# A change to a kernel

A Trainium2 kernel in raw Bass. Each change is traced through the code before it is run; then its result is given, and at the end why.

## The inputs

From the reference program:

~~~python
kernel_name = 'mk_adj_ffn_d1_adj_r2_54eb05'
~~~

The reference program's inputs, by name, type and shape:

~~~text
x: float32 [1354, 256]
adj: float32 [1354, 1354]
L0_gnn_Wq: float32 [256, 2048]
L0_gnn_Wk: float32 [256, 2048]
L0_gnn_Wv: float32 [256, 2048]
L0_gnn_Wout: float32 [2048, 256]
L0_ffn_Wg: float32 [256, 8]
L0_ffn_bg: float32 [8]
L0_ffn_W1: float32 [8, 256, 1024]
L0_ffn_b1: float32 [8, 1024]
L0_ffn_W2: float32 [8, 1024, 256]
L0_ffn_b2: float32 [8, 256]
~~~

## The kernel

This version passes the check below. Parts that the changes do not touch are left out, as marked.

~~~python
from contextlib import ExitStack
import concourse.bass as bass
from concourse import mybir
ALU = mybir.AluOpType
ACT = mybir.ActivationFunctionType
AX = mybir.AxisListType
F32 = mybir.dt.float32
F16 = mybir.dt.float16
I32 = mybir.dt.int32
U32 = mybir.dt.uint32
P = 128
N = 1354
D = 256
H = 8
E = 8
FF = 1024
DT = D // P
FT = FF // P
T = (N + P - 1) // P
# ... lines 20 to 24 left out
BLOCKS = (2 * N + E * (P - 1)) // P
# ... lines 26 to 35 left out
XR, YR = 4, 4
QUADS = (BLOCKS - 1) // 4
GROUPS = 15
EPS = 1e-5
# ... lines 40 to 42 left out
S_V = 2.0 ** 8
# ... lines 44 to 47 left out
S_ACC = S_V
# ... lines 49 to 52 left out
assert BLOCKS == 4 * QUADS + 1 and PG[2][1] == 4
MASKED = -1.0e6
FLOOR = 1.5 * 2.0 ** 30
EARLY = 6
BATCHES = ((0, 3), (3, EARLY), (EARLY, 8), (8, T - 1), (T - 1, T))
# ... lines 58 to 65 left out
def build(nc, x, xp, adj, Wq, Wk, Wv, Wout, Wg, bg, W1, b1, W2, b2, out, w_split, yn_rows):
    with ExitStack() as ctx:
# ... lines 68 to 140 left out
        w1_or_yn = f.take(2 * 2048 + XR * 2 * D, F16)
        w1_lo = w1_or_yn[:, 0:2 * 2048].rearrange("p (j f n) -> p j f n", j=2, f=DT)
        last_hT = w1_lo[:, 1, :, :].rearrange("p f n -> p (f n)").rearrange("p (s f n) -> p s f n", s=2, f=FT)
        xb = w1_or_yn[:, 2 * 2048:].rearrange("p (j n) -> p j n", j=XR)
# ... lines 145 to 154 left out
        we = f.take(E * 8192, F16).rearrange("p (e n) -> p e n", e=E)
        w1_s = [we[:, :, 2048 * s:2048 * (s + 1)].rearrange("p e (f n) -> p e f n", f=DT) for s in range(2)]
        w2_s = [we[:, :, 4096 + 2048 * s:4096 + 2048 * (s + 1)].rearrange("p e (f n) -> p e f n", f=FT)
# ... lines 158 to 162 left out
        xT = f.take(2 * 2 * D, F16).rearrange("p (r s f n) -> p r s f n", r=2, s=2, f=DT)
        block_hot = f.take(2 * T * BLOCKS, F16).rearrange("p (k t j) -> p k t j", k=2, t=T)
        block_id = f.take(2 * T * BLOCKS, F16).rearrange("p (k t j) -> p k t j", k=2, t=T)
# ... lines 166 to 176 left out
        jb_i = f.take(BLOCKS + 1, I32)
        jb_f = f.take(BLOCKS + 1, F16)
# ... lines 179 to 201 left out
        block_gate = f.take(2 * 2 * T * BLOCKS, F16).rearrange("p (s k t j) -> p s k t j", s=2, k=2, t=T)
        spare = f.take(BLOCKS, F32)
        token = f.take(BLOCKS, U32)
        slot_gate = f.take(BLOCKS, F32)
        jcmp = f.take((BLOCKS + 1) * E, F32).rearrange("p (j e) -> p j e", e=E)
        jexp = f.take(BLOCKS + 1, F32)
# ... lines 208 to 219 left out
        GLOG = ((0, 3, 7), (3, EARLY, 4), (EARLY, T - 1, 7), (T - 1, T, 4))
# ... lines 221 to 224 left out
        token_ps, gate_ps = ps[:, 4, 0:BLOCKS], ps[:, 5, 0:BLOCKS]
        names = """jexp_step base_step place_step rows_step gate_step ends_step newton2_step newton_step consts_ready x_tail_zero xp_loaded x_loaded b1_loaded xmean_set half_set xvar_done guess_done rstd_done
# ... lines 227 to 232 left out
            yn_early yn_late yn_out ynsp_hi ynsp_lo ynT_done ynT_ready gate_in wg_hi wg_lo gates_done glog_ready top8_ready idx_ready idxf_ready gap_ready expgap_ready
# ... lines 234 to 238 left out
            base_scale_ready base_bias_ready base_ready base_stored b2_loaded experts_ready ex_T ex_x ex_w ex_h gelu_done ex_h_hi ex_h_lo ex_o
# ... lines 240 to 243 left out
        x_in = [sem(f"x_in{r}") for r in range(XR)]
        x_turned = [sem(f"x_turned{r}") for r in range(2)]
        expert_loaded = [sem(f"expert_loaded{e}") for e in range(E)]
# ... lines 247 to 291 left out
        def _(sp):
# ... lines 293 to 358 left out
                    sp.dma_start(acc[:, 0:T - 1, :], xp[0:(T - 1) * P, :].rearrange("(t p) d -> p t d", p=P)).then_inc(s["xp_loaded"], 16)
                    sp.wait_ge(s["x_tail_zero"], 1)
                    sp.dma_start(acc[0:TAIL, T - 1, :], xp[(T - 1) * P:N, :]).then_inc(s["xp_loaded"], 16)
                    sp.wait_ge(s["w_lo"], ROOM)
                sp.dma_start(bias[:, a:b, :], adj[a * P:b * P, :].rearrange("(t p) n -> p t n", p=P)).then_inc(adj_in[k], 16)
            sp.wait_ge(s["tail_zero"], 1)
            sp.dma_start(bias[0:TAIL, T - 1, :], adj[(T - 1) * P:N, :]).then_inc(adj_in[3], 16)
            sp.wait_ge(s["prob_pad"], 1)
            piece = 0
            for h in range(H - 1):
                for t in range(T):
                    turn(h, t)
                    if t == 7:
                        rows_turn(h + 1)
                    if t == 8 and h < H - 2:
                        rows_in(h + 2)
                    if t == 5 and h > 0:
                        expert_piece(piece)
                        piece += 1
                wout(h + 1)
                for _ in range(min(4, 4 * E - piece)):
                    expert_piece(piece)
                    piece += 1
            assert piece == 4 * E
            def expert_in(e):
                sp.dma_start(we[:, e, :].rearrange("p (k n) -> p k n", k=4), w_split[e * P:(e + 1) * P, :, :]).then_inc(expert_loaded[e], 16)
            def experts_in(es):
                for e in es:
                    sp.wait_ge(expert_loaded[e], 16)
                    sp.sem_inc(s["experts_ready"], 1)
            h = H - 1
            def row_turn(t):
                sp.wait_ge(s["ynsp_lo"], t + 1)
                sp.dma_start_transpose(ynT[:, t, :, :, :].rearrange("p s f n -> p (s f) n"),
                                       ynsp[:, t, :, :].rearrange("p s d -> p (s d)")).then_inc(y_turned[t // 3], 16)
            sp.wait_ge(s["proj_done"], GROUPS * h + 12)
            for t in range(T):
                turn(h, t)
                if t == 0:
                    sp.wait_ge(s["logits_done"], T * h + 1)
                    expert_in(0)
                if t == 2:
                    sp.wait_ge(s["piece_stored"], 16 * 4 * E)
                    sp.dma_start(wg_sb, Wg.rearrange("(f p) e -> p f e", p=P)).then_inc(s["gate_in"], 16)
                    sp.dma_start(bgbc, bg.partition_broadcast(P)).then_inc(s["gate_in"], 16)
                    sp.dma_start(b2bc, b2.partition_broadcast(P)).then_inc(s["b2_loaded"], 16)
                if t == 6:
                    row_turn(0)
                if t == 7:
                    row_turn(1)
                    row_turn(2)
# ... lines 410 to 442 stand in the diff
            gp = nc.gpsimd
            gp.memset(ident[:], 0.0).then_inc(s["consts_ready"], 1)
            pool.wait_ge(s["consts_ready"], 1)
            gp.affine_select(out=ident[:], in_=ident[:], compare_op=ALU.not_equal, fill=1.0, base=0,
                             pattern=[[-1, P]], channel_multiplier=1).then_inc(s["consts_ready"], 1)
            pool.wait_ge(s["consts_ready"], 2)
            gp.tensor_scalar(ident16[:], ident[:], 1.0, None, ALU.mult).then_inc(s["consts_ready"], 1)
            gp.memset(wscale[:], S_W).then_inc(s["consts_ready"], 1)
            gp.memset(zero[:], 0.0).then_inc(s["consts_ready"], 1)
            def rows_guess(h):
                pool.wait_ge(s["xvar_done"], h + 1)
                gp.tensor_tensor(xrstd[:], xvar[:], minus_half[:, 0:2], ALU.pow).then_inc(s["guess_done"], 1)
            gp.memset(minus_half[:], -0.5).then_inc(s["half_set"], 1)
            pool.wait_ge(s["half_set"], 1)
            gp.memset(prow[:, 1, N + REST:NP], 0.0).then_inc(s["prob_pad"], 1)
            gp.memset(qT[:, :, :, N:QW], 0.0).then_inc(s["pads_ready"], 1)
            gp.memset(vT[:, :, :, N:QW], 0.0).then_inc(s["pads_ready"], 1)
            rows_guess(0)
            pool.wait_ge(s["w_lo"], ROOM)
            gp.memset(bias[:, T - 1, :], 0.0).then_inc(s["tail_zero"], 1)
            rows_guess(1)
            pool.wait_ge(s["masks_ready"], T)
            pool.wait_ge(s["consts_ready"], 5)
            gp.memset(pool_credit[:], 0.0).then_inc(s["stage_free"], 2)
            def split_piece(n):
                e, q = n // 4, n % 4
                src = stage[:, q % 2, :]
                pool.wait_ge(s[f"piece_loaded{q % 2}"], 16 * (n // 2) + 16)
                gp.tensor_tensor(src, src, wscale[:].to_broadcast([P, 1024]), ALU.mult).then_inc(s["piece_scaled"], 1)
                pool.wait_ge(s["piece_scaled"], n + 1)
                gp.tensor_tensor(split_out[:, 0, :], src, zero[:].to_broadcast([P, 1024]), ALU.add).then_inc(s["piece_hi"], 1)
                pool.wait_ge(s["piece_hi"], n + 1)
                gp.tensor_tensor(split_out[:, 1, :], src, split_out[:, 0, :], ALU.subtract).then_inc(s["stage_free"], 1)
                pool.wait_ge(s["stage_free"], n + 3)
                a, c = 2 * (q // 2), (q % 2) * 1024
                gp.dma_start(w_split[e * P:(e + 1) * P, a:a + 2, c:c + 1024], split_out).then_inc(s["piece_stored"], 16)
                pool.wait_ge(s["piece_stored"], 16 * n + 16)
            piece = 0
            for h in range(H - 1):
                if h > 0:
                    rows_guess(h + 1)
                    split_piece(piece)
                    piece += 1
                for _ in range(min(4, 4 * E - piece)):
                    split_piece(piece)
                    piece += 1
            assert piece == 4 * E
            pool.wait_ge(s["piece_stored"], 16 * 4 * E)
            gp.iota(iota_i, pattern=[[1, P]], base=0, channel_multiplier=0).then_inc(s["route_ints"], 1)
            gp.iota(jb_i, pattern=[[P, BLOCKS + 1]], base=0, channel_multiplier=0).then_inc(s["route_ints"], 1)
            gp.iota(ids_i[:, 0:T], pattern=[[P, T]], base=1, channel_multiplier=1).then_inc(s["route_ints"], 1)
# ... lines 494 to 510 left out
            for n, (a, b) in enumerate(((0, 3), (3, EARLY))):
# ... lines 512 to 514 left out
            for t in range(T):
                pool.wait_ge(s["ynsp_lo"], t + 1)
                rows = ynsp[:, t, :, :].rearrange("p s d -> p (s d)")
                gp.dma_start(yn_rows[t * P:(t + 1) * P, :], rows).then_inc(s["yn_out"], 16)
                if t == 0:
                    gp.dma_start(yn_rows[NP:N + P, :], rows[0:N + P - NP, :]).then_inc(s["yn_out"], 16)
            def gather(j):
                gp.indirect_dma_start(xb[:, j % XR, :], None, yn_rows[:, :],
                                      bass.IndirectOffsetOnAxis(ap=token[:, j:j + 1], axis=0)).then_inc(x_in[j % XR], 16)
            pool.wait_ge(s["spare_ready"], 2)
            pool.wait_ge(s["yn_out"], 16 * (T + 1))
            for j in range(XR):
                gather(j)
            for j in range(BLOCKS):
                if j + XR < BLOCKS:
                    if j < 2:
                        pool.wait_ge(s["ex_T"], j + 1)
                    else:
                        pool.wait_ge(x_turned[j % 2], 16 * (j // 2))
                    pool.wait_ge(x_in[j % XR], 16 * (j // XR + 1))
                    gather(j + XR)
# ... lines 536 to 543 left out
        def _(act):
            A = nc.scalar
            def copy(dst, src, scale):
                return A.activation(dst, src, ACT.Copy, scale=scale)
# ... lines 548 to 561 left out
            def probs(h, t):
# ... lines 563 to 566 left out
                A.activation(prob[:, 0:N], logits, ACT.Exp, bias=shift[:], scale=1.0 / HALF,
                             accum_out=col(sums, t)).then_inc(s["exp_done"], 1)
            def probs_hi(h, t):
# ... lines 570 to 578 left out
                A.activation(prow[:, 0, 0:N], prob[:, 0:N], act_to, scale=scale)
                A.activation(prow[:, 0, N:NP], prob[:, NP - P:N - REST], act_to, scale=scale).then_inc(s["p_hi"], 1)
# ... lines 581 to 588 left out
            def row_scaled(t):
# ... lines 590 to 592 left out
                A.activation(yn[:, t % 2, :], acc[:, t, :], ACT.Identity, bias=col(rbias, t), scale=col(rstd, t)).then_inc(s["yn_early"], 1)
            def row_hi(t):
                act.wait_ge(s["rbias_ready"], batch_of(t))
                A.activation(ynsp[:, t, 0, :], acc[:, t, :], ACT.Identity, bias=col(rbias, t), scale=col(rstd, t)).then_inc(s["ynsp_hi"], 1)
            def row_base(t):
                act.wait_ge(s["base_scale_ready"], batch_of(t))
                act.wait_ge(s["base_bias_ready"], batch_of(t))
                if t < T - 1:
                    act.wait_ge(s["yn_early"], t + 1)
                else:
                    act.wait_ge(s["yn_late"], 1)
                act.wait_ge(s["ynsp_hi"], t + 1)
                A.activation(acc[:, t, :], acc[:, t, :], ACT.Identity, bias=col(base_bias, t), scale=col(base_scale, t)).then_inc(s["base_ready"], 1)
            def row_T_out(t):
                act.wait_ge(s["ynT_done"], t - EARLY + 1)
                if t >= 8:
                    act.wait_ge(s["gates_done"], t - 7)
                copy(ynT[:, t % 8, :, :, :].rearrange("p s f n -> p (s f n)"), ynT_ps[t - EARLY], 1.0).then_inc(s["ynT_ready"], 1)
            def root(n, a, b):
                act.wait_ge(s["var2_done"], n)
                A.activation(std[:, a:b], std[:, a:b], ACT.Sqrt, scale=1.0 / (S_X * S_X)).then_inc(s["std2_done"], 1)
            def head(h, first=False, last=False):
# ... lines 615 to 620 left out
                        weights_hi(range(k + 3, k + 5))
                act.wait_ge(s["wo_loaded"], 16 * h + 16)
                copy(wo_s[:, 0, :, :], wo_in, S_W).then_inc(s["wo_hi"], 1)
                for k in range(8, 12):
                    group(h, k)
                group(h, 12)
                probs(h, 0)
                for k in range(13, GROUPS):
                    group(h, k)
                probs_hi(h, 0)
                for t in range(1, T if last else T - 1):
                    probs(h, t)
                    probs_hi(h, t)
                    if first and t == 2:
                        act.wait_ge(s["xp_loaded"], 32)
                        copy(acc[:, :, :], acc[:, :, :], S_ACC).then_inc(s["acc_done"], 1)
                    if t == 6 and not last:
                        rows_hi(h + 1)
                    if last and t == 6:
                        act.wait_ge(s["gate_in"], 32)
                        copy(wg_s[:, 0, :, :], wg_sb, S_W).then_inc(s["wg_hi"], 1)
                    if last and t == 6:
                        for k in range(3):
                            row_scaled(k)
                            row_hi(k)
                    if last and t == 8:
                        for k in range(3):
                            row_base(k)
                    if last and t == 9:
                        for k in range(3, EARLY - 1):
                            row_scaled(k)
                            row_hi(k)
            act.wait_ge(s["consts_ready"], 5)
            A.activation(act_dummy[:, 0:1], zero[:], ACT.Exp)
            weights_hi(range(2))
            rows_hi(0)
            weights_hi(range(2, 4))
            head(0, first=True)
            for h in range(1, H - 1):
                head(h)
            head(H - 1, last=True)
            row_scaled(EARLY - 1)
            row_hi(EARLY - 1)
            A.activation(act_dummy[:, 1:2], zero[:], ACT.Sqrt)
            root(3, 6, 8)
            for t in range(6, 8):
                row_scaled(t)
                row_hi(t)
            for t in range(3, EARLY):
                row_base(t)
            root(4, 8, 10)
# ... lines 672 to 685 stand in the diff
            act.wait_ge(s["gap_ready"], 1)
            A.activation(expgap, gap, ACT.Exp).then_inc(s["expgap_ready"], 1)
            A.activation(act_dummy[:, 2:3], zero[:], ACT.Gelu)
            def gelu(j, e):
                for ft in range(FT):
                    if ft % 4 == 0:
                        act.wait_ge(s["ex_h"], 2 * j + ft // 4 + 1)
                        act.wait_ge(s["ex_h_lo"], 2 * j + ft // 4 + 1)
                    last = A.activation(hid[:, ft * P:(ft + 1) * P], flat[:, 512 * H_BANK + ft * P:512 * H_BANK + (ft + 1) * P],
# ... lines 695 to 702 stand in the diff
                for u in range(4):
# ... lines 704 to 709 stand in the diff
            def row_stats(tag, t):
                return V.bn_stats(stats[:, t, :], acc[:, t, :]).then_inc(s["stats%s_done" % tag], 1)
            def row_vars(tag, a, b, eps):
                dve.wait_ge(s["stats%s_done" % tag], b)
                for t in range(a, b):
                    V.bn_aggr(meanvar[:, t, :], stats[:, t, :]).then_inc(s["meanvar%s_done" % tag], 1)
                dve.wait_ge(s["meanvar%s_done" % tag], b)
                V.tensor_scalar(std[:, a:b], meanvar[:, a:b, 1], eps, None, ALU.add).then_inc(s["var%s_done" % tag], 1)
            def rows_var(h):
                dve.wait_ge(s["x_loaded"], 32 * (h + 1))
                for t, k in HROWS:
                    V.bn_stats(xstats[0:k, t, :], xh[0:k, t, :]).then_inc(s["rows_step"], 1)
                dve.wait_ge(s["rows_step"], 4 * h + 2)
                for t, k in HROWS:
                    V.bn_aggr(xmeanvar[0:k, t, :], xstats[0:k, t, :]).then_inc(s["rows_step"], 1)
                dve.wait_ge(s["rows_step"], 4 * h + 4)
                V.tensor_scalar(xvar[:], xmeanvar[:, :, 1], EPS, None, ALU.add).then_inc(s["xvar_done"], 1)
            def rows_scale(h):
                dve.wait_ge(s["xvar_done"], h + 1)
                dve.wait_ge(s["guess_done"], h + 1)
                V.tensor_tensor(xhalf[:], xrstd[:], xrstd[:], ALU.mult).then_inc(s["newton_step"], 1)
                dve.wait_ge(s["newton_step"], 3 * h + 1)
                V.tensor_tensor(xhalf[:], xhalf[:], xvar[:], ALU.mult).then_inc(s["newton_step"], 1)
                dve.wait_ge(s["newton_step"], 3 * h + 2)
                V.tensor_scalar(xhalf[:], xhalf[:], -0.5, 1.5, ALU.mult, ALU.add).then_inc(s["newton_step"], 1)
                dve.wait_ge(s["newton_step"], 3 * h + 3)
                V.tensor_tensor(xrstd[:], xrstd[:], xhalf[:], ALU.mult).then_inc(s["rstd_done"], 1)
            def rows_normal(h):
                dve.wait_ge(s["rstd_done"], h + 1)
                for t, k in HROWS:
                    V.tensor_scalar(xh[0:k, t, :], xh[0:k, t, :], xmeanvar[0:k, t, 0:1], xrstd[0:k, t:t + 1], ALU.subtract, ALU.mult
                                    ).then_inc(s["xn_ready"], 1)
            def rows_lo(h):
                dve.wait_ge(s["xT_hi"], h + 1)
                if h > 0:
                    for t, k in XS_ROWS:
                        last = V.scalar_tensor_tensor(xsp[0:k, t, 1, :], xh[0:k, t, :], S_X, xsp[0:k, t, 0, :], ALU.mult, ALU.subtract)
                    last.then_inc(s["xs_lo"], 1)
                    return
                V.scalar_tensor_tensor(xnT[:, 1, :, 0:HR], xT_ps, S_X, xnT[:, 0, :, 0:HR], ALU.mult, ALU.subtract).then_inc(s["xT_lo"], 1)
            V.memset(xh[32:64, 1, :], 0.0).then_inc(s["xmean_set"], 1)
            V.memset(accT[:], 0.0).then_inc(s["xmean_set"], 1)
            V.memset(xmeanvar[:], 1.0).then_inc(s["xmean_set"], 1)
            V.memset(acc[:, T - 1, :], 0.0).then_inc(s["x_tail_zero"], 1)
            dve.wait_ge(s["xmean_set"], 3)
            rows_var(0)
            rows_scale(0)
            rows_normal(0)
            def weights_lo(chunks):
                for c in chunks:
                    dve.wait_ge(s["w_hi"], c + 1)
# ... lines 761 to 800 left out
            def gather_rows(h, t):
                i = h * T + t
                V.reciprocal(recip[:], col(sums, t)).then_inc(s["recip_ready"], 1)
                n = h * (T - 2) + t + 1
                dve.wait_ge(s["recip_ready"], n)
                V.tensor_scalar(norm[:], col(rowmax, t), 0.5 * HALF * MASKED, recip[:], ALU.is_gt, ALU.mult).then_inc(s["norm_ready"], 1)
                dve.wait_ge(s["norm_ready"], n)
                dve.wait_ge(s["av_done"], i + 1)
                if i == 0:
                    dve.wait_ge(s["acc_done"], 1)
                V.scalar_tensor_tensor(acc[:, t, :], ps[:, (LAST_O_BANK[t] if h == H - 1 else O_BANK[t % 2]), 0:D], norm[:], acc[:, t, :], ALU.mult, ALU.add).then_inc(s["acc_done"], 1)
            def mask_part(t):
                dve.wait_ge(adj_in[[a <= t < b for a, b in ADJ].index(True)], 16)
                if t == 0:
                    dve.wait_ge(s["w_lo"], 12)
                if t >= 2:
                    dve.wait_ge(s["masks_ready"], t - 1)
                V.tensor_scalar(masked[t % 2], bias[:, t, :], 0.0, S_LOGIT * MASKED, ALU.is_equal, ALU.mult).then_inc(s["masks_made"], 1)
                dve.wait_ge(s["masks_made"], t + 1)
                V.scalar_tensor_tensor(bias[:, t, :], bias[:, t, :], S_LOGIT / HALF, masked[t % 2], ALU.mult, ALU.add).then_inc(s["masks_ready"], 1)
# ... lines 821 to 836 left out
            def ln_base(n, a, b):
                V.tensor_scalar(base_scale[:, a:b], rstd[:, a:b], 1.0 / S_X, 1.0 / S_ACC, ALU.mult, ALU.add).then_inc(s["base_scale_ready"], 1)
# ... lines 839 to 865 left out
                dve.wait_ge(s["idxf_ready"], n)
                for k in range(2):
                    V.tensor_tensor(one[:, k, a:b, :], iota_f[:, 0:E].unsqueeze(1).to_broadcast([P, b - a, E]),
                                    idxf[:, a:b, k:k + 1].to_broadcast([P, b - a, E]), ALU.is_equal).then_inc(s["onehot_ready"], 1)
                dve.wait_ge(s["onehot_ready"], 2 * n)
                V.tensor_tensor(chosen[:, a:b, :], one[:, 0, a:b, :], one[:, 1, a:b, :], ALU.add).then_inc(s["chosen_ready"], 1)
            def place(n, a, b, ranks):
                dve.wait_ge(s["rank_done"], n)
                V.tensor_tensor(pick[:, :, a:b, :], one[:, :, a:b, :], ranks.unsqueeze(1).to_broadcast([P, 2, b - a, E]), ALU.mult).then_inc(s["place_step"], 1)
                dve.wait_ge(s["place_step"], 2 * n - 1)
                V.tensor_reduce(rankp[:, :, a:b], pick[:, :, a:b, :], AX.X, ALU.add).then_inc(s["place_step"], 1)
                dve.wait_ge(s["place_step"], 2 * n)
                V.tensor_scalar(floor[:, :, a:b], rankp[:, :, a:b], 0.5 - P // 2, FLOOR, ALU.add, ALU.add).then_inc(s["floor_ready"], 1)
                dve.wait_ge(s["floor_ready"], n)
                V.tensor_scalar(block_e[:, :, a:b], floor[:, :, a:b], FLOOR, None, ALU.subtract).then_inc(s["block_e_ready"], 1)
                V.scalar_tensor_tensor(neg_row[:, :, a:b], floor[:, :, a:b], FLOOR, rankp[:, :, a:b], ALU.subtract, ALU.subtract).then_inc(s["neg_row_ready"], 1)
            def rows_hot(n, k, a, b):
                dve.wait_ge(s["neg_row_ready"], n)
                for t in range(a, b):
                    V.tensor_scalar(row_hot[:, k, t, :], iota_n, neg_row[:, k, t:t + 1], None, ALU.is_equal).then_inc(s["row_hot_ready"], 1)
            def group(h, k):
                dve.wait_ge(s["proj_hi"], GROUPS * h + k + 1)
                hi, src, scale = group_io(k, 0)
                lo, _, _ = group_io(k, 1)
                if k == GROUPS - 1:
                    V.scalar_tensor_tensor(vo_low, src[:, 3, :], scale, hi[:, 3, :], ALU.mult, ALU.subtract)
                    hi, lo, src = hi[:, 0:3, :], lo[:, 0:3, :], src[:, 0:3, :]
                V.scalar_tensor_tensor(lo, src, scale, hi, ALU.mult, ALU.subtract).then_inc(s["proj_lo"], 1)
            def stats2(t):
                dve.wait_ge(s["acc_done"], T * (H - 1) + t + 2)
                row_stats("2", t)
            def head(h, first=False, last=False):
                group(h, 0)
                group(h, 1)
                if not first:
                    gather_rows(h - 1, T - 3)
                else:
                    weights_lo(range(4, 6))
                group(h, 2)
                group(h, 3)
                if not first:
                    probs_lo(h - 1, T - 1)
                else:
                    weights_lo(range(6, 8))
                    dve.wait_ge(s["b1_done"], 1)
                    V.tensor_copy(b1T[:], ps[:, 6, 0:E * FT]).then_inc(s["b1_ready"], 1)
                group(h, 4)
                group(h, 5)
                if first:
                    weights_lo(range(8, 10))
                group(h, 6)
# ... lines 917 to 945 stand in the diff
                        row_lo(3 * (t // 3) - 6)
                        row_lo(3 * (t // 3) - 5)
                    if t == 3 and not last:
                        rows_var(h + 1)
                    if t == 5 and not last:
                        rows_scale(h + 1)
                        rows_normal(h + 1)
                    if t >= LAG:
                        gather_rows(h, t - LAG)
                        if last:
                            stats2(t - LAG)
                    if not last and t >= T - 2:
                        pair_scale(h, t)
                    if last and t == 6:
                        fold_pair()
                    if last and t in (6, 9):
                        n = t // 3 - 1
                        ln_newton(n, 3 * n - 3, 3 * n)
                        ln_bias(n, 3 * n - 3, 3 * n)
                        ln_base(n, 3 * n - 3, 3 * n)
                    if last and t == 7:
                        row_lo(2)
                    if t == 7 and not last:
                        rows_lo(h + 1)
                    if last and t == 8:
                        dve.wait_ge(s["wg_hi"], 1)
                        V.scalar_tensor_tensor(wg_s[:, 1, :, :], wg_sb, S_W, wg_s[:, 0, :, :], ALU.mult, ALU.subtract).then_inc(s["wg_lo"], 1)
                if last:
                    row_vars("2", 6, 8, EPS * S_ACC * S_ACC)
                    gather_rows(h, T - 3)
                    stats2(T - 3)
                    probs_lo(h, T - 1)
                    row_lo(EARLY - 1)
                    ln_root(3, 6, 8)
                    ln_bias(3, 6, 8)
                    top_two(0)
                    row_lo(6)
                    row_lo(7)
                    gather_rows(h, T - 2)
                    stats2(T - 2)
                    row_vars("2", 8, 10, EPS * S_ACC * S_ACC)
# ... lines 987 to 998 stand in the diff
                    top_two(1)
                    row_lo(T - 1)
                    top_two(2)
                    choose(1, 0, T - 1)
                    ln_base(5, T - 1, T)
                    top_two(3)
                    choose(2, T - 1, T)
            V.memset(dve_credit[:, 0:1], 0.0).then_inc(s["wo_free"], 1)
            weights_lo(range(2))
            rows_lo(0)
            weights_lo(range(2, 4))
            head(0, first=True)
            for h in range(1, H - 1):
                head(h)
            head(H - 1, last=True)
            place(1, 0, T - 1, rank)
            place(2, T - 1, T, rank_last[:, 0:1, :])
            V.tensor_scalar(padc, rank_last[:, 1, :], P // 2 - 0.5, FLOOR, ALU.add, ALU.add).then_inc(s["ends_step"], 1)
            dve.wait_ge(s["ends_step"], 1)
            V.tensor_scalar(padf, padc, FLOOR, None, ALU.subtract).then_inc(s["ends_step"], 1)
            dve.wait_ge(s["ends_step"], 2)
            V.tensor_tensor_scan(ends, onesr, padf, 0.0, ALU.mult, ALU.add).then_inc(s["ends_step"], 1)
            dve.wait_ge(s["ends_step"], 3)
            V.tensor_tensor(base, ends, padf, ALU.subtract).then_inc(s["ends_step"], 1)
            dve.wait_ge(s["ends_step"], 4)
            dve.wait_ge(s["place_step"], 4)
            V.tensor_tensor(pick, one, base.unsqueeze(1).unsqueeze(1).to_broadcast([P, 2, T, E]), ALU.mult).then_inc(s["base_step"], 1)
            dve.wait_ge(s["base_step"], 1)
            V.tensor_reduce(basep, pick, AX.X, ALU.add).then_inc(s["base_step"], 1)
            dve.wait_ge(s["base_step"], 2)
            dve.wait_ge(s["block_e_ready"], 2)
            V.tensor_tensor(blockf, basep, block_e, ALU.add).then_inc(s["blockf_ready"], 1)
            dve.wait_ge(s["blockf_ready"], 1)
            for k in range(2):
                V.tensor_tensor(block_hot[:, k, :, :], jb_f[:, 0:BLOCKS].unsqueeze(1).to_broadcast([P, T, BLOCKS]),
                                blockf[:, k, :].unsqueeze(2).to_broadcast([P, T, BLOCKS]), ALU.is_equal).then_inc(s["block_hot_ready"], 1)
                dve.wait_ge(s["block_hot_ready"], k + 1)
                V.tensor_tensor(block_id[:, k, :, :], block_hot[:, k, :, :], ids[:, 0:T].unsqueeze(2).to_broadcast([P, T, BLOCKS]),
                                ALU.mult).then_inc(s["block_id_ready"], 1)
            for k in range(2):
                rows_hot(2, k, 0, T)
            V.tensor_tensor(gap, top8[:, :, 1], top8[:, :, 0], ALU.subtract).then_inc(s["gap_ready"], 1)
            dve.wait_ge(s["token_done"], 1)
            V.scalar_tensor_tensor(spare, token_ps, 0.0, ids[:, T:T + 1].to_broadcast([P, BLOCKS]), ALU.is_equal, ALU.mult
                                   ).then_inc(s["spare_ready"], 1)
            dve.wait_ge(s["spare_ready"], 1)
            V.scalar_tensor_tensor(token, token_ps, -1.0, spare, ALU.add, ALU.add).then_inc(s["spare_ready"], 1)
            V.tensor_tensor(jcmp[0:1, :, :], jb_f[0:1, :].unsqueeze(2).to_broadcast([1, BLOCKS + 1, E]),
                            ends[0:1, :].unsqueeze(1).to_broadcast([1, BLOCKS + 1, E]), ALU.is_ge).then_inc(s["jexp_step"], 1)
            dve.wait_ge(s["jexp_step"], 1)
# ... lines 1049 to 1052 left out
            word = jexp[0:1, 5:BLOCKS + 1:4]
# ... lines 1054 to 1073 left out
            def x_parts(j):
                dve.wait_ge(s["ex_T"], j + 1)
                V.tensor_copy(xT[:, j, :, :, :].rearrange("p s f n -> p (s f n)"), xt_bank).then_inc(s["ex_x"], 1)
            def w1_low(j, place, e):
                dve.wait_ge(s["experts_ready"], e + 1)
# ... lines 1079 to 1096 left out
            def quad(i, first=False, last=False):
                nonlocal ahead
                e = ahead
                for u in range(4):
# ... lines 1101 to 1103 left out
                    if not (last and u == 3):
                        dve.wait_ge(s["ex_h"], 2 * j)
# ... lines 1106 to 1117 left out
            dve.wait_ge(s["yn_out"], 16 * (T + 1))
            w1_low(0, 0, e[0])
            x_parts(0)
            for a in range(2):
                for k in range(2):
                    V.tensor_tensor(block_gate[:, a, k, :, :], block_hot[:, k, :, :],
                                    gate_s[:, a, k, :].unsqueeze(2).to_broadcast([P, T, BLOCKS]), ALU.mult).then_inc(s["block_gate_ready"], 1)
# ... lines 1125 to 1136 left out
        def _(pe):
# ... lines 1138 to 1226 left out
            def gates(t):
                if t < EARLY:
                    pe.wait_ge(y_turned[t // 3], 48)
                else:
                    pe.wait_ge(s["ynT_ready"], t - EARLY + 1)
# ... lines 1232 to 1242 left out
            def row_T(t):
                pe.wait_ge(s["ynsp_lo"], t + 1)
                if t == T - 1:
                    pe.wait_ge(s["ynT_ready"], 1)
                else:
                    pe.wait_ge(s["logits_done"], T * H)
                for q in range(2 * DT):
                    last = M.transpose(ynT_ps[t - EARLY][:, q * P:(q + 1) * P], ynsp[:, t, q // DT, (q % DT) * P:(q % DT + 1) * P], ident16[:])
                last.then_inc(s["ynT_done"], 1)
# ... lines 1252 to 1261 left out
                last.then_inc(s["av_hi_done"], 2)
                pe.wait_ge(s["turned_lo"], 16 * (i + 2))
                for half in range(2):
                    for c in range(T):
                        k, part = (P, 0) if c < T - 1 else (TAIL + REST, 1)
                        last = M.matmul(outs[half], vo[0:k, part, c, half * P:(half + 1) * P], pairT[0:k, 1 - place, c, 0:PAIRED],
                                        start=False, stop=c == T - 1)
                last.then_inc(s["av_done"], 2)
            def pair_turned():
                pe.wait_ge(s["logits_done"], T * (H - 1) + 7)
                for half in range(2):
                    cols = accT[:, half, :]
                    M.transpose(fold_ps[:, half * P:(half + 1) * P], cols[:, 0:P], ident[:])
                    last = M.transpose(fold_ps[0:TAIL, D + half * P:D + (half + 1) * P], cols[:, P:PAIRED], ident[:])
                last.then_inc(s["fold_done"], 1)
            def head(h, first=False):
                if not first:
                    project(h, 0)
                    project(h, 1)
                    attend(h - 1, T - 3)
                project(h, 2, first)
                project(h, 3, first)
                if first:
                    pe.wait_ge(s["b1_loaded"], 16)
                    M.transpose(ps[:, 6, 0:E * FT], b1rows, ident[0:E * FT, 0:E * FT]).then_inc(s["b1_done"], 1)
                project(h, 4, first)
                project(h, 5, first)
                for k in range(6, 9):
                    project(h, k, first)
                if not first:
                    attend_pair(h - 1)
                for k in range(9, 12):
                    project(h, k, first)
                scores(h, 0)
                for k in range(12, 15):
                    project_out(h, k)
                for t in range(1, T):
                    scores(h, t)
                    if t >= LAG:
                        attend(h, t - LAG)
                    if h == H - 1 and t == 6:
                        pair_turned()
            project(0, 0, True)
            pe.wait_ge(s["pads_ready"], 2)
            project(0, 1, True)
            head(0, first=True)
            for h in range(1, H):
                head(h)
            attend(H - 1, T - 3)
            pe.wait_ge(s["wg_lo"], 1)
            for t in range(3):
# ... lines 1313 to 1324 stand in the diff
            gates(10)
            pe.wait_ge(s["route_consts"], 9)
            pe.wait_ge(s["chosen_ready"], 1)
            pe.wait_ge(s["acc_done"], T * H)
            M.matmul(rank, ones, chosen[:, T:T + 1, :].to_broadcast([P, T - 1, E]), start=True, stop=False)
            for t in range(T - 2):
                M.matmul(rank[:, t + 1:T - 1, :], ones, chosen[:, t:t + 1, :].to_broadcast([P, T - 2 - t, E]),
                         start=False, stop=False, skip_group_check=True)
            M.matmul(rank, tri, chosen[:, 0:T - 1, :], start=False, stop=True).then_inc(s["rank_done"], 1)
            pe.wait_ge(s["ynT_ready"], 4)
            for t in range(T - 1):
                M.matmul(rank_last, ones, chosen[:, t:t + 1, :].to_broadcast([P, 2, E]), start=t == 0, stop=False)
            pe.wait_ge(s["chosen_ready"], 2)
            M.matmul(rank_last[:, 0:1, :], tri, chosen[:, T - 1:T, :], start=False, stop=False, skip_group_check=True)
            M.matmul(rank_last[:, 1:2, :], ones[0:TAIL, :], chosen[0:TAIL, T - 1:T, :], start=False, stop=False, skip_group_check=True)
            M.matmul(rank_last, ones, chosen[:, T:T + 1, :].to_broadcast([P, 2, E]), start=False, stop=True).then_inc(s["rank_done"], 1)
            for k in range(2):
                pe.wait_ge(s["block_id_ready"], k + 1)
                for t in range(T):
                    pe.wait_ge(s["row_hot_ready"], T * k + t + 1)
                    last = M.matmul(token_ps, row_hot[:, k, t, :], block_id[:, k, t, :], start=k == 0 and t == 0, stop=k == 1 and t == T - 1)
            last.then_inc(s["token_done"], 1)
            def block_T(j):
                pe.wait_ge(x_in[j], 16)
                if j > 0:
                    pe.wait_ge(s["ex_x"], j)
                for q in range(2 * DT):
                    last = M.transpose(xt_bank[:, q * P:(q + 1) * P], xb[:, j, q * P:(q + 1) * P], ident16[:])
                last.then_inc(s["ex_T"], 1)
            def w1_part(e, place, a, k, ft):
                if a == 1:
                    return w1_lo[:, place, k, ft * P:(ft + 1) * P]
                return w1_s[a][:, bass.ds(e, 1), k, ft * P:(ft + 1) * P].rearrange("p e n -> p (e n)")
            def block_H(j, e, place, first=False):
                pe.wait_ge(s["experts_ready"], e + 1)
                if j < 2:
                    pe.wait_ge(s["ex_x"], j + 1)
                else:
                    pe.wait_ge(x_turned[j % 2], 16 * (j // 2))
                pe.wait_ge(s["ex_w"], j + 1)
                for half in range(2):
                    if not first:
                        pe.wait_ge(s["gelu_done"], 2 * j - 1 + half)
                    for ft in range(4 * half, 4 * half + 4):
                        for k in range(DT):
                            last = three(flat[:, 512 * H_BANK + ft * P:512 * H_BANK + (ft + 1) * P],
                                         lambda a: w1_part(e, place, a, k, ft),
                                         lambda b: xT[:, j % 2, b, k, :], k == 0, k == DT - 1)
                    last.then_inc(s["ex_h"], 1)
            def block_O(j, e, first=False, last=False):
                if not first and not last:
# ... lines 1376 to 1439 left out
~~~

## The check

Each version is built for the chip and then run in the instruction-level simulator with its race detector on. The run must end, and the outputs must be finite and agree with the reference within bounds. A version can fail by a data race, a semaphore race, a deadlock, NaN or inf, wrong values, a read of memory that it has not written, or a refusal by the build. The simulator fills memory that was never written with NaN and refuses most reads of bytes that still belong to an earlier tile.

## Change 1, to the kernel above

~~~diff
--- before.py
+++ after.py
@@ -410,33 +410,21 @@
             for k in range(3, EARLY):
                 row_turn(k)
             sp.wait_ge(s["logits_done"], T * H)
-            for e in range(1, 5):
+            for e in range(1, 3):
                 expert_in(e)
+            sp.wait_ge(s["yn_out"], 16 * (T + 1))
+            expert_in(3)
             experts_in(range(3))
             sp.wait_ge(s["base_ready"], T)
             for rows, view in token_rows(out, acc[:, :, :]):
                 sp.dma_start(rows, view).then_inc(s["base_stored"], 16)
-            def x_turn(j):
-                sp.wait_ge(x_in[j % XR], 16 * (j // XR + 1))
-                sp.wait_ge(s["ex_h"], 2 * (j - 1))
-                sp.dma_start_transpose(xT[:, j % 2, :, :, :].rearrange("p s f n -> p (s f) n"), xb[:, j % XR, :]).then_inc(x_turned[j % 2], 16)
-            for j in range(2):
-                sp.wait_ge(x_in[j], 16)
             sp.wait_ge(s["av_done"], T * H)
-            expert_in(5)
-            experts_in((3,))
-            x_turn(2)
-            expert_in(6)
-            experts_in((4,))
-            x_turn(3)
-            expert_in(7)
-            experts_in((5,))
-            x_turn(4)
-            experts_in((6,))
-            x_turn(5)
-            experts_in((7,))
-            for j in range(6, BLOCKS):
-                x_turn(j)
+            experts_in((3, 4))
+            for e in range(5, E):
+                for k in range(4):
+                    sp.dma_start(we[:, e, 2048 * k:2048 * (k + 1)], w_split[e * P:(e + 1) * P, k, :]).then_inc(expert_loaded[e], 16)
+                    sp.wait_ge(expert_loaded[e], 16 * (k + 1))
+                sp.sem_inc(s["experts_ready"], 1)
             sp.wait_ge(s["mixed"], 16 * BLOCKS)
         @block.gpsimd
         def _(pool):
@@ -672,14 +660,13 @@
             for t in range(8, 10):
                 row_scaled(t)
                 row_hi(t)
-            row_base(6)
+            root(5, 10, 11)
             row_T_out(6)
             row_T_out(7)
-            root(5, 10, 11)
-            row_T_out(8)
             row_hi(10)
-            row_T_out(9)
-            row_T_out(10)
+            for t in range(8, T):
+                row_T_out(t)
+            row_base(6)
             for t in range(7, T):
                 row_base(t)
             A.activation(act_dummy[:, 1:2], zero[:], ACT.Exp)
@@ -695,8 +682,13 @@
                                         ACT.Gelu, bias=b1T[:, bass.ds(e * FT + ft, 1)], scale=1.0 / (S_X * S_W))
                     if ft % 4 == 3:
                         last.then_inc(s["gelu_done"], 1)
+            def x_turn(j):
+                act.wait_ge(x_in[j % XR], 16 * (j // XR + 1))
+                act.wait_ge(s["ex_h"], 2 * (j - 1))
+                A.dma_start_transpose(xT[:, j % 2, :, :, :].rearrange("p s f n -> p (s f) n"), xb[:, j % XR, :]).then_inc(x_turned[j % 2], 16)
             act.wait_ge(s["block_expert_ready"], 1)
             gelu(0, experts_of(A, 0)[0])
+            x_turn(2)
             ahead = experts_of(A, 0)
             for i in range(QUADS):
                 e = ahead
@@ -704,6 +696,8 @@
                     if u == 2 and i < QUADS - 1:
                         ahead = experts_of(A, i + 1)
                     gelu(4 * i + u + 1, e[u + 1])
+                    if 4 * i + u + 3 < BLOCKS:
+                        x_turn(4 * i + u + 3)
         @block.vector
         def _(dve):
             V = nc.vector
@@ -917,29 +911,28 @@
                 group(h, 7)
                 if first:
                     weights_lo(range(10, 12))
-                    mask_part(0)
                 dve.wait_ge(s["wo_hi"], h + 1)
                 V.scalar_tensor_tensor(wo_s[:, 1, :, :], wo_in, S_W, wo_s[:, 0, :, :], ALU.mult, ALU.subtract).then_inc(s["wo_free"], 1)
                 if not first:
                     gather_pair(h - 1)
                 for k in range(8, 12):
                     group(h, k)
-                    if first and k == 9:
-                        mask_part(1)
+                if first:
+                    mask_part(0)
                 row_logits(h, 0)
                 row_shift(h, 0)
                 for k in range(12, GROUPS):
                     group(h, k)
                 if first:
-                    mask_part(2)
+                    mask_part(1)
                 probs_lo(h, 0)
                 for t in range(1, T):
                     row_logits(h, t)
                     row_shift(h, t)
                     if t >= 2:
                         probs_lo(h, t - 1)
-                    if first and t + 2 < T:
-                        mask_part(t + 2)
+                    if first and t + 1 < T:
+                        mask_part(t + 1)
                     if last and t in (6, 9):
                         row_vars("2", t - 6, t - 3, EPS * S_ACC * S_ACC)
                     if last and t in (7, 10):
@@ -987,12 +980,12 @@
                     ln_base(3, 6, 8)
                     ln_root(4, 8, 10)
                     ln_bias(4, 8, 10)
+                    gather_rows(h, T - 1)
+                    stats2(T - 1)
+                    row_vars("2", T - 1, T, EPS * S_ACC * S_ACC)
                     row_lo(8)
                     row_lo(9)
                     ln_base(4, 8, 10)
-                    gather_rows(h, T - 1)
-                    stats2(T - 1)
-                    row_vars("2", T - 1, T, EPS * S_ACC * S_ACC)
                     ln_root(5, T - 1, T)
                     ln_bias(5, T - 1, T)
                     row_scaled(T - 1)
@@ -1313,12 +1306,10 @@
                 gates(t)
             attend(H - 1, T - 2)
             attend(H - 1, T - 1)
-            row_T(6)
-            row_T(7)
+            for t in range(EARLY, T - 1):
+                row_T(t)
             for t in range(3, EARLY):
                 gates(t)
-            row_T(8)
-            row_T(9)
             for t in range(EARLY, T - 1):
                 gates(t)
             row_T(10)
~~~

### Trace

1. The hunks, in diff order:
   - SP tail: experts 1 and 2 are loaded, then a wait on `yn_out`, then expert 3. The `x_turn` calls leave SP. One `experts_in` call covers experts 3 and 4. Experts 5 to 7 arrive in four pieces each. This touches `we`, `expert_loaded`, `experts_ready`, `x_turned` and `x_in`.
   - ACT normalisation tail: `root(5, 10, 11)` comes earlier, `row_T_out(8..10)` follows `row_hi(10)`, and `row_base(6)` comes later.
   - ACT expert part: `x_turn` is defined here and issued from the ACT queue, touching `xT`, `xb` and `x_turned`.
   - DVE head: `mask_part` shifts by one (`bias`, `masked`, `masks_ready`).
   - DVE tail: `gather_rows(h, T - 1)`, its stats and its vars come before `row_lo(8)`.
   - PE: `row_T(6..9)` come before `gates(3..5)`.

2. Constants: N = 1354 gives T = 11. BLOCKS = (2708 + 8 * 127) // 128 = 3724 // 128 = 29, so QUADS = 7. The wait on `yn_out` is 16 * 12 = 192.

3. SP `yn_out` wait. Pool issues 11 row DMAs plus one extra at t == 0, so 12 * 16 = 192 arrives. Each needs `ynsp_lo >= t + 1`, with the last needing 11. Could those depend on SP work placed after the wait? `row_lo(10)` needs `row_hi(10)` and DVE order. The SP transposes feeding `gates(0..5)` are `row_turn(0..5)`, all issued before the wait. Nothing printed in that chain needs `base_stored` or a later expert, so this wait is met.

4. Expert loads, counted one expert at a time. `expert_in(0)` is issued in the last head at t == 0. The old tail gave `range(1, 5)` = 1, 2, 3, 4, then `expert_in(5)`, `expert_in(6)` and `expert_in(7)`: eight loads with expert 0. The new tail gives `range(1, 3)` = 1, 2, then `expert_in(3)`, then `for e in range(5, E)` = 5, 6, 7. With expert 0 that is 0, 1, 2, 3, 5, 6, 7. Expert 4 is not among them.

5. Is expert 4 awaited? `experts_in((3, 4))` runs `sp.wait_ge(expert_loaded[e], 16)` for e = 3, then e = 4. The semaphores are separate: `expert_loaded = [sem(f"expert_loaded{e}") for e in range(E)]`. For e = 3 the 16 come from `expert_in(3)`, and `experts_ready` goes to 4. For e = 4 an increment of `expert_loaded[4]` is required.

6. Could another line supply it? The only printed increments of that list are inside `expert_in(e)` and in the new piece loop, whose e starts at 5. Both hunk headers begin at line 410, so nothing above this hunk was added or removed, and SP lines from 359 to the hunk are printed. The old code already loaded expert 4 from the removed `range(1, 5)` and waited for exactly 16. A second hidden load would have written the same `we` slice twice. The hunks that follow add no `expert_loaded` increment. So `expert_loaded[4]` stays at 0 and SP stops at that wait.

7. Consequence: SP never issues experts 5, 6 or 7, and `experts_ready` stops at 4. The DVE wait `experts_ready >= e + 1` in `w1_low` and the PE wait in `block_H` cannot be met once e is 4 or more. Even apart from them, SP never reaches `mixed`, so the run cannot end.

8. Piece loop: piece k waits for 16 * (k + 1) before piece k + 1 is issued, so no two DMAs in flight share the count. The slice is 2048 elements at 2048 * k of 8192, and the source `w_split[..., k, :]` is the same quarter as in `expert_in`. This part is sound but not reached.

9. `x_turn` on ACT: the first call is `x_turn(2)` after `gelu(0)`, then `x_turn(4i + u + 3)` after `gelu(4i + u + 1)`. Trips: i = 0, u = 0 gives 3; i = 3, u = 2 gives 17; i = 6, u = 1 gives 28; i = 6, u = 2 gives 29, which is excluded. All of 2..28 are covered once. `ex_h >= 2(j - 1)` means block j - 2 has been read from `xT[:, j % 2]`, and `gelu(j - 2)` already waited for the same count, so nothing new blocks there.

10. `x_in` counts: `x_turn(4)` waits for `x_in[0] >= 32`. Pool issues `gather(4)` only after `ex_T >= 1` and `x_in[0] >= 16`, so the two gathers are not in flight together. The removed SP waits for `x_in[0]` and `x_in[1]` protect no remaining SP access. `x_turn(6)` needs `gather(6)`, which needs `x_turned[0] >= 16` from `x_turn(2)`. No loop forms.

11. Transpose streams: the Trainium skill's DMA page says the plain DMA transpose may be issued from SP or ACT, and that two streams in flight together corrupt each other. SP's last transposes are `row_turn(3..5)`. PE waits for `y_turned >= 48` in `gates(3..5)`, well before the `ex_h` that ACT awaits, so the streams do not overlap.

12. Masks: `mask_part(0)` and `mask_part(1)` run before the t loop, and t = 1, 5, 9 give parts 2, 6, 10. Part t precedes `row_logits(h, t)` in each case. The count reaches 11, as Pool expects.

13. Tail reorder: `row_T(8)` waits for `ynsp_lo >= 9`, now after `gather_rows(h, 10)`. That needs `attend(H - 1, T - 1)`, which PE issues before the `row_T` loop. `root(5)` needs the `row_vars` output that precedes `row_lo(8)`. `row_hi(10)` then needs `ln_bias(5)`, which needs `root(5)`, already issued. `gates(6..9)` need `ynT_ready` up to 4, from `row_T_out(6..9)`, and `row_T_out(8)` and `row_T_out(9)` need only the earliest gates. `row_T(10)` follows with `ynsp_lo >= 11`. The inner waits of `gates` and `top_two` are left out, but no cycle shows in the printed lines.

14. Weighing: the missing load of expert 4 is certain on every schedule, and its wait is unconditional. The printed lines show no race or build refusal ahead of it. The forecast is that SP waits for ever on `expert_loaded[4]`, and the run ends as a deadlock.

Verdict before the run: it deadlocks (chance of passing: 3 in 100).

### Result

The version deadlocked.

~~~text
DeadlockException: Deadlock detected!
simulate(): machine quiescent with 5 timeline(s) still parked — deadlock:
  Core 0: SP is stuck at I-788 (EventSemaphore, just before kernel.py:425): expert_loaded4 (Sem247) is 0 and must be >= 16. Nothing found on this core adds to it.
  Core 0: DVE is stuck at I-24463 (FusedRegOps, just before kernel.py:1072): experts_ready (Sem211) is 4 and must be >= 5. SP I-788 (EventSemaphore, just before kernel.py:425) would add 1, but SP is stuck at it; 3 more instructions would add to it.
  Core 0: PE is stuck at I-19266 (EventSemaphore, just before kernel.py:1134): experts_ready (Sem211) is 4 and must be >= 5. SP I-788 (EventSemaphore, just before kernel.py:425) would add 1, but SP is stuck at it; 3 more instructions would add to it.
  Core 0: ACT is stuck at I-3404 (EventSemaphore, just before kernel.py:681): ex_h (Sem215) is 24 and must be >= 25. PE I-19341 (Matmult, kernel.py:1134) would add 1, but comes 33 instructions after I-19266, where PE is stuck; 33 more instructions would add to it.
  Core 0: PL is stuck at I-1309 (EventSemaphore, just before kernel.py:529): ys_ready (Sem221) is 10 and must be >= 11. DVE I-7308 (TensorScalarPtr, kernel.py:1089) would add 1, but comes 5 instructions after I-24463, where DVE is stuck; 18 more instructions would add to it.
~~~

## Trying a fix

Steps 4 to 7 found this fault: `expert_loaded4` is 0 and must reach 16, with no adder on the core, so `experts_ready` stays at 4. A repair must supply the one load of expert 4; directly after `expert_in(3)` it precedes `experts_in((3, 4))` and keeps the new `yn_out` wait.

~~~diff
--- before.py
+++ after.py
@@ -415,4 +415,5 @@
             sp.wait_ge(s["yn_out"], 16 * (T + 1))
             expert_in(3)
+            expert_in(4)
             experts_in(range(3))
             sp.wait_ge(s["base_ready"], T)
~~~

Expert 4 is loaded once, later than in the passing version, which also waited for all of `logits_done`; its slice should therefore be free. `experts_ready` can then climb to 8. The risk is what the deadlock hid: experts 5 to 7 no longer follow the waits on `x_in`, and left-out buffers may share their slices. The `yn_out` wait likely covers that, so a pass is favoured. Chance of passing: 83 in 100.

The patched version passed the check.

The run confirms that the load of expert 4 was all that was missing: it cures the fault, and nothing hidden behind it failed; the version was not run on a chip. The change stays whole. The load gives up only its old place ahead of the `yn_out` wait; just before `experts_in((3, 4))` would also supply it. The forecast's "likely" rests on left-out buffers. No hunk was tested alone.

## Why change 1 failed

The rule comes from the code and the message: a wait for a count needs increments that some instruction supplies, and here each expert has its own semaphore, so no other expert's load can stand in. Before the change, `range(1, 5)` included 4 and so supplied the count that the wait needs. A chip would hang too, since the increment is absent from the program; the Trainium skill's page on debugging hangs lists unsatisfiable semaphore waits as a usual cause.

The trace in hindsight. The forecast was right. Step 4 decided it by listing the loads one by one and finding expert 4 missing; steps 5 and 6 tied that to the wait for 16. Step 6 partly infers that left-out SP lines hold no second load; the message settles this. The patched version keeps the `yn_out` wait, the piece loop, the ACT transposes, the mask shift and the tail reorder, and it leaves the two `x_in` waits out of SP, so the doubts closed in steps 3 and 8 to 13 are settled for the simulator.

To carry over. When a change splits or moves a loop of loads that each have their own semaphore, list every index loaded afterwards and match it against every index awaited.
